# A change to a kernel

A Trainium2 kernel in raw Bass. Each change is traced through the code before it is run; then its result is given, and at the end why.

## The inputs

From the reference program:

~~~python
kernel_name = 'mk_prb_d1_jaxref_r4_5739b7'
~~~

The reference program's inputs, by name, type and shape:

~~~text
L0_attn_x: float32 [2, 4096, 256]
L0_attn_W_qkv: float32 [256, 768]
L0_attn_b_qkv: float32 [768]
L0_ffn_W_exp: float32 [256, 1024]
L0_ffn_b_exp: float32 [1024]
L0_ffn_up_weights: float32 [10, 512, 2, 2]
L0_ffn_up_bias: float32 [1024]
L0_ffn_down_weights: float32 [10, 512, 2, 2]
L0_ffn_W_con: float32 [1024, 256]
L0_ffn_b_con: float32 [256]
L0_ffn_down_bias: float32 [256]
~~~

## The kernel

This version passes the check below. Parts that the changes do not touch are left out, as marked.

~~~python
# ... lines 1 to 4 stand in the diff
BF16 = mybir.dt.bfloat16
F32R = mybir.dt.float32r
ALU = mybir.AluOpType
ACT = mybir.ActivationFunctionType
AX_X = mybir.AxisListType.X
P = 128
BANK = 512
EPS = 1e-5
HEADS = 16
class Chain:
    def __init__(self, engine, sem, done=0):
        self.engine, self.sem, self.done = engine, sem, done
    def __call__(self, instruction):
        self.done = self.done + 1
        instruction.then_inc(self.sem, 1)
        self.engine.wait_ge(self.sem, self.done)
def attention_and_butterfly_ffn(nc, x, w_qkv, b_qk_columns, b_v, w_exp, b_exp, up_planes, up_bias_columns, down_planes,
                                w_con_t, b_con, down_bias, out):
    B, N, D = x.shape
    HD = D // HEADS
    KD = D // P
    TILES = B * N // P
    CT = BANK // P
    CHUNKS = TILES // CT
    HID = w_exp.shape[1]
    HT = HID // P
    STAGES = up_planes.shape[0]
    PAIRS = HID // 2
    QB = 2048
    SUPER = B * N * HEADS // QB
    QG = QB // BANK
    QT = QB // P
    KT = N // P
# ... lines 38 to 56 stand in the diff
    out_tiles = out.rearrange("b (t p) d -> p (b t) d", p=P)
    with ExitStack() as ctx:
        before_ffn = ctx.enter_context(ExitStack())
        def sb(name, shape, dt=F32, until=ctx):
            return until.enter_context(nc.sbuf_tensor(name, shape, dt))
        def sem(name):
            return ctx.enter_context(nc.semaphore(name))
        psum = ctx.enter_context(nc.psum_tensor("psum", [P, 8, BANK], F32))
# ... lines 65 to 70 left out
        w_down_t = sb("w_down_t", [P, KD, HID])
        planes = sb("planes", [P, 2, 4, PAIRS], until=before_ffn)
# ... lines 73 to 78 stand in the diff
        wqkv = sb("wqkv", [P, KD, 3 * D], until=prepare)
        bqk = sb("bqk", [P, 2 * KD], until=prepare)
        bv = sb("bv", [P, D], until=prepare)
        btail = sb("btail", [P, 2, D], until=prepare)
        stats = sb("stats", [P, 2 * CT, 6], until=prepare)
        mv = sb("mv", [P, 2 * CT, 2], until=prepare)
        std = sb("std", [P, 2, CT], until=prepare)
        rstd = sb("rstd", [P, 2, CT], until=prepare)
        eps = sb("eps", [P, 1], until=prepare)
        wait_slot = sb("wait_slot", [P, 1], until=prepare)
        xn = sb("xn", [P, 2 * CT, D], until=prepare)
# ... lines 90 to 98 stand in the diff
                for first, part, copies in ((0, 0, 2), (2, 1, 1)):
                    src = q_dram[part:part + 1, rows, QB * half:QB * half + QB].to_broadcast([copies, HD, QB])
                    dst = q_rows[slot][lower + HD * first:lower + HD * (first + copies), :].bitcast(F32)
                    sp.dma_start(dst, src).then_inc(s_q[slot], 16)
        def load_k(sp, head, slot):
            rows = bass.ds(HD * head, HD)
            for half in range(2):
                for first, count in ((0, 2), (2, 1)):
# ... lines 107 to 112 stand in the diff
        s_x = [sem(f"x_loaded{n}") for n in range(2)]
        s_moments = sem("moments_done")
# ... lines 115 to 118 left out
        s_xt_ps = sem("xt_transposed")
        s_xt = sem("xt_copied")
# ... lines 121 to 126 stand in the diff
        s_v_out = [sem(f"v_stored{n}") for n in range(2)]
        s_xt_out = [sem(f"xt_stored{n}") for n in range(2)]
        def from_chunk(m):
# ... lines 130 to 143 stand in the diff
                nc.gpsimd.memset(ident[:, :], 0.0).then_inc(s_ident, 1)
# ... lines 145 to 153 left out
                nc.gpsimd.tensor_tensor(btail[:, 0, :], btail[:, 0, :], btail[:, 1, :], ALU.add).then_inc(s_res, 1)
# ... lines 155 to 161 left out
            def _(sp):
# ... lines 163 to 172 left out
                def step(c, i, p, before, left):
# ... lines 174 to 179 stand in the diff
                        sp.wait_ge(s_moments, 2 * CT * (c + 3))
                        sp.dma_start(y[:, bass.ds(CT * c + 4 * CT, CT), :],
                                     x_tiles[:, bass.ds(CT * c + 4 * CT, CT), :]).then_inc(s_x[p], 16)
                    b, of_row = c // (CHUNKS // B), c % (CHUNKS // B)
                    sp.wait_ge(s_xt, KD * c + KD)
                    sp.dma_start(xnt_dram[:, :, bass.ds(BANK * c, BANK)], xnt[:, KD * p:KD * p + KD, :]).then_inc(s_xt_out[p], 16)
                    for m in range(2 * KD):
                        sp.wait_ge(s_parts, 2 * KD * c + m + 1)
                        rows = bass.ds(D * b + P * (m % KD), P)
# ... lines 189 to 198 stand in the diff
                    act.wait_ge(s_moments, 2 * CT * c + 2 * CT)
# ... lines 200 to 205 left out
                for k in range(KD):
                    nc.scalar.copy(xnt[:, k, :], ps_xt[:, k, :]).then_inc(s_xt, 1)
                act.wait_ge(s_w, 16 * 5)
                def step(c, i, p, before, left):
                    def copy_next(q):
# ... lines 211 to 214 left out
                        for k in range(KD):
                            nc.scalar.copy(xnt[:, KD * q + k, :], ps_xt[:, k, :]).then_inc(s_xt, 1)
                    for m in range(2 * KD):
                        if m == KD and left > 1:
                            copy_next(1 - p)
                        act.wait_ge(s_qk_ps, 2 * KD * c + m + 1)
                        if before:
                            act.wait_ge(s_parts_out[m], 16 * c)
                        nc.scalar.activation(in_chunk_order(m, parts[:, PARTS * m, :]), from_chunk(m),
# ... lines 224 to 230 stand in the diff
                    return y[:, bass.ds(CT * c + t, 1), :].rearrange("p o d -> p (o d)")
# ... lines 232 to 255 left out
                def low_part(c, m):
                    dve.wait_ge(s_high, 2 * KD * c + m + 1)
                    high = in_chunk_order(m, parts[:, PARTS * m, :].bitcast(F32))
                    nc.vector.scalar_tensor_tensor(in_chunk_order(m, parts[:, PARTS * m + 1, :]), from_chunk(m),
                                                   bqk[:, m:m + 1], high, ALU.add, ALU.subtract).then_inc(s_parts, 1)
                def step(c, i, p, before, left):
                    if left > 2:
                        moments(c + 2, i + 1, p)
                    for m in range(KD):
# ... lines 265 to 272 stand in the diff
                        dve.wait_ge(s_v_ps, 2 * c + t + 1)
                        dst = v_sb[:, HEADS * p:HEADS * p + HEADS, 2 * HD * t:2 * HD * t + 2 * HD]
# ... lines 275 to 281 stand in the diff
                    pe.wait_ge(s_xn, CT * c + CT)
                    if not first:
                        pe.wait_ge(s_xt, KD * c)
                    for k in range(KD):
                        for t in range(CT):
                            last = nc.tensor.transpose(ps_xt[:, k, P * t:P * t + P],
                                                       xn[:, CT * p + t, P * k:P * k + P], ident[:, :])
                    last.then_inc(s_xt_ps, 1)
# ... lines 290 to 292 left out
                def step(c, i, p, before, left):
# ... lines 294 to 296 left out
                    for m in range(2 * KD):
                        if m == KD and left > 1:
                            transposes(c + 1, 1 - p)
                        for k in range(KD):
                            last = nc.tensor.matmul(ps_qk[:, m, :], wqkv[:, k, P * m:P * m + P],
                                                    xnt[:, KD * p + k, :], start=(k == 0), stop=(k == KD - 1))
                        last.then_inc(s_qk_ps, 1)
                    if before:
                        pe.wait_ge(s_v, 2 * c)
                    for t in range(CT):
                        for k in range(KD):
                            last = nc.tensor.matmul(ps_v[:, t // 2, (t % 2) * D:(t % 2) * D + D],
                                                    xnt[:, KD * p + k, P * t:P * t + P],
# ... lines 310 to 361 stand in the diff
            for p in range(2):
                engine.wait_ge(s_v_out[p], 16 * CHUNKS // 2)
                engine.wait_ge(s_xt_out[p], 16 * CHUNKS // 2)
        with nc.Block() as block:
            @block.gpsimd
            def _(pool):
                wait_for_stores(pool)
                nc.gpsimd.memset(probs[0:MAX_PARTS, 0, :], 1.0).then_inc(s_ones, 1)
                ones = Chain(pool, s_set)
                ones(nc.gpsimd.memset(v_cols[:, :, HD:HD + 1], 1.0))
                ones(nc.gpsimd.memset(v_cols[:, :, HD + 1:VW], 0.0))
                chain = Chain(pool, s_fold)
                chain(nc.gpsimd.memset(w_up[:, 2, :], 0.0))
# ... lines 375 to 419 stand in the diff
                sp.wait_ge(s_ones, 1)
                for slot in range(2):
# ... lines 422 to 472 stand in the diff
                    nc.vector.tensor_copy(neg_parts[:, 0:QT], neg_max[:, :]).then_inc(s_fin, 1)
                def low_part(m):
# ... lines 475 to 628 stand in the diff
        xn_low = sb("xn_low", [P, 2 * KD, BANK], F32R)
        gelus = sb("gelus", [P, 2, BANK])
        hidden_high = sb("hidden_high", [P, HT, BANK], F32R)
        hidden_low = sb("hidden_low", [P, HT, BANK], F32R)
# ... lines 633 to 671 left out
                def step(c, p, more=True):
                    if more:
                        sp.wait_ge(s_xp, c + 1)
                        load(c + 2, p)
                    sp.wait_ge(s_d, c + 1)
                    tiles = bass.ds(CT * c, CT)
                    sp.dma_start(out_tiles[:, tiles, :], y[:, tiles, :]).then_inc(s_out, 16)
# ... lines 679 to 727 left out
                def step(c, i, p, first):
                    up(c, i, p, first)
                    down(c, p, first)
# ... lines 731 to 737 left out
                def step(c, i, p, first):
                    for m in range(HT):
                        act.wait_ge(s_h_ps, HT * c + m + 1)
                        if not first or m >= 2:
                            act.wait_ge(s_h_low, HT * c + m - 1)
                        nc.scalar.activation(gelus[:, m % 2, :], ps_h[:, m % 4, :], ACT.Gelu,
                                             bias=bias_up[:, 1, m:m + 1]).then_inc(s_h, 1)
                        act.wait_ge(s_h, HT * c + m + 1)
                        nc.scalar.copy(hidden_high[:, m, :], gelus[:, m % 2, :]).then_inc(s_h_high, 1)
# ... lines 747 to 776 left out
                def step(c, i, p, left):
                    for m in range(HT):
                        dve.wait_ge(s_h_high, HT * c + m + 1)
                        nc.vector.tensor_tensor(hidden_low[:, m, :], gelus[:, m % 2, :], hidden_high[:, m, :].bitcast(F32),
                                                ALU.subtract).then_inc(s_h_low, 1)
                    if left > 1:
                        split_xn(c + 1, i + p, 1 - p)
                    dve.wait_ge(s_d_ps, c + 1)
                    tiles = y[:, bass.ds(CT * c, CT), :]
                    nc.vector.tensor_tensor(tiles, ps_d[:, :, 0:D], tiles, ALU.add).then_inc(s_d, 1)
# ... lines 787 to 791 left out
def kernel(L0_attn_x, L0_attn_W_qkv, L0_attn_b_qkv, L0_ffn_W_exp, L0_ffn_b_exp, L0_ffn_up_weights, L0_ffn_up_bias,
# ... lines 793 to 800 left out
    D = L0_attn_x.shape[-1]
# ... lines 802 to 812 left out
    for name, a in data.items():
        a = np.ascontiguousarray(a)
        arrays[f"in_{name}"] = a
        args.append(nc.dram_tensor(f"in_{name}", a.shape, mybir.dt.from_np(a.dtype), kind="ExternalInput").ap())
# ... lines 817 to 821 left out
~~~

## The check

Each version is built for the chip and then run in the instruction-level simulator with its race detector on. The run must end, and the outputs must be finite and agree with the reference within bounds. A version can fail by a data race, a semaphore race, a deadlock, NaN or inf, wrong values, a read of memory that it has not written, or a refusal by the build. The simulator fills memory that was never written with NaN and refuses most reads of bytes that still belong to an earlier tile.

## Change 1, to the kernel above

~~~diff
--- before.py
+++ after.py
@@ -1,4 +1,5 @@
 from contextlib import ExitStack
+from itertools import accumulate
 import concourse.bass as bass
 from concourse import mybir
 F32 = mybir.dt.float32
@@ -38,19 +39,22 @@
     PARTS = 2
     ROWS = 3 * HD
     VW = 32
-    REGIONS = QT * N // (2 * BANK)
     MAX_PARTS = 2
     HALF_N = N // 2
     HALF_P = P // 2
     UNITS = KT // 2
     EXPS = QG * KT
-    ITEMS = REGIONS + 1
-    TURN_POS = 4
-    AHEAD = 14
-    BEHIND = 4
-    LEAD = 6
+    PIECES = N // BANK
+    TILES_ALL = SUPER * QT
+    UNITS_ALL = SUPER * UNITS
+    TURN_TILE = 2
+    AHEAD = QT + 5
+    COLUMNS = PIECES - 1
+    WEIGHT_OPS = 36
+    LOWEST = -3.4e38
     q_dram = nc.dram_tensor("q_parts", [PARTS, B * D, N], F32, kind="Internal").ap()
     k_dram = nc.dram_tensor("k_parts", [PARTS, B * D, N], F32, kind="Internal").ap()
+    diff_dram = nc.dram_tensor("k_difference_parts", [PARTS, B * D, BANK], F32, kind="Internal").ap()
     v_dram = nc.dram_tensor("v_columns", [B * HEADS, P, KT, HD], F32, kind="Internal").ap()
     xnt_dram = nc.dram_tensor("xn_transposed", [P, KD, B * N], F32, kind="Internal").ap()
     x_tiles = x.rearrange("b (t p) d -> p (b t) d", p=P)
@@ -73,6 +77,7 @@
         fold = sb("fold", [P, 3, PAIRS], until=before_ffn)
         q_rows = [sb("q_rows0", [P, QB], F32R, until=before_ffn)]
         k_rows = [sb("k_rows0", [P, HALF_N], F32R, until=before_ffn)]
+        k_diff = [sb("k_diff0", [P, BANK], F32R, until=before_ffn)]
         prepare = ctx.enter_context(ExitStack())
         def row(vector, n=P):
             return vector.rearrange("(a d) -> a d", a=1).to_broadcast([n, vector.shape[0]])
@@ -90,9 +95,11 @@
         xnt = sb("xnt", [P, 2 * KD, BANK], until=prepare)
         v_sb = sb("v_sb", [P, 2 * HEADS, CT * HD], until=prepare)
         parts = sb("parts", [P, 2 * KD * PARTS, BANK], F32R, until=prepare)
+        k_kept = sb("k_kept", [P, KD, BANK], until=prepare)
+        diff_parts = sb("diff_parts", [P, KD * PARTS, BANK], F32R, until=prepare)
         s_q = [sem(f"q_rows_loaded{n}") for n in range(4)]
         s_k = [sem(f"k_rows_loaded{n}") for n in range(2)]
-        LOADS = 4
+        LOADS, K_LOADS = 4, 6
         def load_q(sp, head, half, slot):
             rows = bass.ds(HD * head, HD)
             for lower in (0, HALF_P):
@@ -107,6 +114,10 @@
                     src = k_dram[0:count, rows, HALF_N * half:HALF_N * half + HALF_N]
                     lower = HALF_P * half + HD * first
                     sp.dma_start(k_rows[slot][lower:lower + HD * count, :].bitcast(F32), src).then_inc(s_k[slot], 16)
+            for first, count in ((0, 2), (2, 1)):
+                lower = HALF_P + HD * first
+                sp.dma_start(k_diff[slot][lower:lower + HD * count, :].bitcast(F32), diff_dram[0:count, rows, :])\
+                  .then_inc(s_k[slot], 16)
         ps_xt, ps_qk, ps_v = psum[:, 0:2, :], psum[:, 2:6, :], psum[:, 6:8, :]
         s_w = sem("weights_loaded")
         s_ident = sem("ident_made")
@@ -121,6 +132,11 @@
         s_qk_ps = sem("qk_multiplied")
         s_high = sem("high_part_done")
         s_parts = sem("parts_done")
+        s_kept = sem("k_kept")
+        s_diff = sem("k_difference_done")
+        s_diff_high = sem("k_difference_high_part")
+        s_diff_low = sem("k_difference_split")
+        s_diff_out = sem("k_difference_stored")
         s_v_ps = sem("v_multiplied")
         s_v = sem("v_done")
         s_parts_out = [sem(f"parts_stored{n}") for n in range(2 * KD)]
@@ -130,14 +146,11 @@
             return ps_qk[:, m, :].rearrange("p (k t) -> p k t", t=QT) if m < KD else ps_qk[:, m, :]
         def in_chunk_order(m, dst):
             return dst.rearrange("p (t k) -> p k t", t=QT) if m < KD else dst
-        def chunk_loop(engine, step):
-            for p in range(2):
-                step(p, 0, p, p, CHUNKS - p)
-            with engine.Fori(1, CHUNKS // 2 - 2) as i:
-                for p in range(2):
-                    step(2 * i + p, i, p, 2, CHUNKS)
-            for c in range(CHUNKS - 4, CHUNKS):
-                step(c, c // 2, c % 2, 2, CHUNKS - c)
+        def chunk_loop(step):
+            for c in range(CHUNKS):
+                step(c, c // 2, c % 2, min(c, 2), CHUNKS - c)
+        IN_ROW = CHUNKS // B
+        DIFF_FROM, DIFF_TO = IN_ROW - 2, IN_ROW - 1
         with nc.Block() as block:
             @block.gpsimd
             def _(pool):
@@ -174,6 +187,7 @@
                     if left == 4:
                         for m in range(2 * KD):
                             sp.wait_ge(s_parts_out[m], 16 * (CHUNKS // B))
+                        sp.wait_ge(s_diff_out, 16 * KD)
                         load_k(sp, 0, 0)
                         load_q(sp, 0, 0, 0)
                     if left > 4:
@@ -189,10 +203,16 @@
                         dst = (q_dram if m < KD else k_dram)[:, rows, bass.ds(BANK * of_row, BANK)]
                         sp.dma_start(dst.rearrange("n r k -> r n k"), parts[:, PARTS * m:PARTS * m + PARTS, :].bitcast(F32))\
                           .then_inc(s_parts_out[m], 16)
+                    if of_row == DIFF_TO:
+                        for k in range(KD):
+                            sp.wait_ge(s_diff_low, KD * b + k + 1)
+                            rows = bass.ds(D * b + P * k, P)
+                            sp.dma_start(diff_dram[:, rows, :].rearrange("n r k -> r n k"),
+                                         diff_parts[:, PARTS * k:PARTS * k + PARTS, :].bitcast(F32)).then_inc(s_diff_out, 16)
                     sp.wait_ge(s_v, 2 * c + 2)
                     dst = v_dram[bass.ds(HEADS * b, HEADS), :, bass.ds(CT * of_row, CT), :].rearrange("h p t d -> p h (t d)")
                     sp.dma_start(dst, v_sb[:, HEADS * p:HEADS * p + HEADS, :]).then_inc(s_v_out[p], 16)
-                chunk_loop(sp, step)
+                chunk_loop(step)
             @block.scalar
             def _(act):
                 def deviation(c, p):
@@ -224,7 +244,14 @@
                                              ACT.Identity, bias=bqk[:, m:m + 1]).then_inc(s_high, 1)
                     if left > 2:
                         deviation(c + 2, p)
-                chunk_loop(act, step)
+                    b, of_row = c // IN_ROW, c % IN_ROW
+                    if of_row == DIFF_TO:
+                        for k in range(KD):
+                            act.wait_ge(s_diff, KD * b + k + 1)
+                            if b > 0:
+                                act.wait_ge(s_diff_out, 16 * KD * b)
+                            nc.scalar.copy(diff_parts[:, PARTS * k, :], k_kept[:, k, :]).then_inc(s_diff_high, 1)
+                chunk_loop(step)
             @block.vector
             def _(dve):
                 def x_tile(c, t):
@@ -265,8 +292,22 @@
                         low_part(c, m)
                     if left > 2:
                         normalise(c + 2, p)
+                    b, of_row = c // IN_ROW, c % IN_ROW
                     for m in range(KD, 2 * KD):
+                        k = m - KD
+                        if of_row == DIFF_FROM:
+                            dve.wait_ge(s_qk_ps, 2 * KD * c + m + 1)
+                            nc.vector.tensor_copy(k_kept[:, k, :], ps_qk[:, m, :]).then_inc(s_kept, 1)
+                        if of_row == DIFF_TO:
+                            dve.wait_ge(s_qk_ps, 2 * KD * c + m + 1)
+                            dve.wait_ge(s_kept, KD * b + k + 1)
+                            nc.vector.tensor_tensor(k_kept[:, k, :], k_kept[:, k, :], ps_qk[:, m, :], ALU.subtract).then_inc(s_diff, 1)
                         low_part(c, m)
+                    if of_row == DIFF_TO:
+                        for k in range(KD):
+                            dve.wait_ge(s_diff_high, KD * b + k + 1)
+                            nc.vector.tensor_tensor(diff_parts[:, PARTS * k + 1, :], k_kept[:, k, :],
+                                                    diff_parts[:, PARTS * k, :].bitcast(F32), ALU.subtract).then_inc(s_diff_low, 1)
                     if before > 1:
                         dve.wait_ge(s_v_out[p], 16 * i)
                     for t in range(2):
@@ -275,7 +316,7 @@
                         nc.vector.tensor_tensor(dst.rearrange("p h (t d) -> p t h d", d=HD),
                                                 ps_v[:, t, :].rearrange("p (t h d) -> p t h d", t=2, d=HD), bv_pair, ALU.add)\
                           .then_inc(s_v, 1)
-                chunk_loop(dve, step)
+                chunk_loop(step)
             @block.tensor
             def _(pe):
                 def transposes(c, p, first=False):
@@ -310,52 +351,65 @@
                                                     wqkv[:, k, 2 * D:3 * D], start=(k == 0), stop=(k == KD - 1))
                         if t % 2:
                             last.then_inc(s_v_ps, 1)
-                chunk_loop(pe, step)
+                chunk_loop(step)
         prepare.close()
         probs = sb("probs", [P, 4, QG * BANK], until=before_ffn)
         v_cols = sb("v_cols", [P, 2 * KT, VW], until=before_ffn)
         q_rows += [sb(f"q_rows{n}", [P, QB], F32R, until=before_ffn) for n in range(1, 4)]
         k_rows += [sb("k_rows1", [P, HALF_N], F32R, until=before_ffn)]
+        k_diff += [sb("k_diff1", [P, BANK], F32R, until=before_ffn)]
         o_t = sb("o_t", [P, QT, VW], until=before_ffn)
-        maxima = sb("maxima", [P, 2, REGIONS], until=before_ffn)
+        maxima = sb("maxima", [P, 2, QT * COLUMNS], until=before_ffn)
         neg_max = sb("neg_max", [P, QT], until=before_ffn)
         neg_parts = sb("neg_parts", [P, MAX_PARTS * QT], BF16, until=before_ffn)
         neg_rows = sb("neg_rows", [MAX_PARTS * QT, P], F32R, until=before_ffn)
         recip = sb("recip", [P, QT], until=before_ffn)
-        ps_max = [psum[:, 0:2, :], psum[:, 2:4, :]]
-        ps_s = psum[:, 4:7, :]
+        spill = sb("spill", [P, 2, BANK], until=before_ffn)
+        merged = sb("merged", [P, BANK], BF16, until=before_ffn)
+        ps_s = psum[:, 0:4, :]
+        ps_max = psum[:, 4:7, :]
         ps_o = psum[:, 7, :]
-        def score_bank(c, e):
-            return (EXPS * c + e) % 3
-        def taken_back(c, e):
-            return 2 if c == 0 and e < 2 else 3
-        def item(m, pos):
-            return ITEMS * m + pos - 1
-        def slot_of(m, pos):
-            return (m + pos + 1) % 2
-        def region_at(pos):
-            return pos if pos < TURN_POS else pos - 1
+        PIECE = [(1, 0), (1, 1), (0, 0), (1, 2), (0, 1), (0, 2), (1, 3), (0, 3)]
+        DIFFERENCE, MERGED = 3, 6
+        SCORE = [(r // 2 % 2, 2 * (r // 4) + r % 2) for r in range(2 * QG)]
+        LAST_OF_HALF = [max(r for r in range(2 * QG) if SCORE[r][0] == h) for h in range(2)]
+        use_of, by_vector, by_scalar = {}, [], []
+        def use(what, vector):
+            use_of[what] = len(by_vector)
+            by_vector.append(int(vector))
+            by_scalar.append(int(not vector))
+        use((0, DIFFERENCE), False)
+        for n in range(TILES_ALL + TURN_TILE + 1):
+            if n % QT == TURN_TILE and n > QT:
+                use(("neg", n // QT - 1), True)
+            for j in range(PIECES if n < TILES_ALL else 0):
+                if j != DIFFERENCE:
+                    use((n, j), True)
+                elif n + 1 < TILES_ALL:
+                    use((n + 1, j), False)
+        vector_uses, scalar_uses = list(accumulate(by_vector)), list(accumulate(by_scalar))
+        def region(n):
+            return ps_max[:, n % 3, :]
         s_ones = sem("k_ones_made")
         s_ones_in = sem("k_ones_in_place")
         s_vc = [sem(f"v_cols_loaded{n}") for n in range(2)]
         s_set = sem("constants_set")
         s_region = sem("region_multiplied")
-        s_region_free = sem("region_slot_free")
+        s_region_free = sem("region_reduced")
+        s_diff_ps = sem("difference_multiplied")
+        s_spilled = sem("difference_rectified")
         s_fin = sem("maxima_finished")
         s_neg_in = sem("neg_rows_in_place")
         s_score = sem("scores_multiplied")
         s_exp = sem("exps_done")
         s_pv = sem("probs_used")
         s_o_free = sem("sums_transposed")
-        s_evac = sem("sums_taken")
+        s_recip = sem("sums_inverted")
+        s_evac = sem("sums_added")
         s_plane = [sem(f"planes_loaded{n}") for n in range(2)]
         s_wld = sem("ffn_weights_loaded")
         s_fold = sem("pool_chain")
         FIN = 3
-        EVAC = 3
-        def superblocks(engine, step):
-            for s in range(SUPER):
-                step(s, s % 4, s // 4, s >= SUPER - 4)
         def wait_for_stores(engine):
             for m in range(2 * KD):
                 engine.wait_ge(s_parts_out[m], 16 * CHUNKS)
@@ -375,45 +429,66 @@
                 pool.dma_start(w_up[:, 0:KD, :], w_exp.rearrange("(k p) n -> p k n", p=P)).then_inc(s_wld, 16)
                 pool.dma_start(w_up[0:1, 2, :], row(b_exp, 1)).then_inc(s_wld, 16)
                 pool.dma_start(w_down_t[:, :, :], w_con_t.rearrange("(k p) n -> p k n", p=P)).then_inc(s_wld, 16)
-                pool.wait_ge(s_wld, 48)
                 turns = [(w_up, 3, up_planes, s) for s in range(STAGES)]
                 turns += [(w_down_t, KD, down_planes, s) for s in reversed(range(STAGES))]
+                rows_of_turns = [(n, r) for n, turn in enumerate(turns) for r in range(turn[1])]
+                mult, add = ALU.mult, ALU.add
                 def load_planes(n):
                     _, _, src, s = turns[n]
                     flat = src[s].rearrange("a b k -> (a b k)")
                     pool.dma_start(planes[:, n % 2, :, :].rearrange("p a k -> p (a k)"), row(flat)).then_inc(s_plane[n % 2], 16)
+                def fold_weights(k):
+                    n, r = rows_of_turns[k // 6]
+                    w, _, _, s = turns[n]
+                    stride, down = 2 ** s, w is w_down_t
+                    pair = w[:, :, :].rearrange("p r (n two s) -> p r n two s", two=2, s=stride)
+                    a, b = pair[:, r, :, 0, :], pair[:, r, :, 1, :]
+                    def plane(to, of):
+                        index = 2 * of + to if down else 2 * to + of
+                        return planes[:, n % 2, index, :].rearrange("p (n s) -> p n s", s=stride)
+                    def tmp(q):
+                        return fold[:, q, :].rearrange("p (n s) -> p n s", s=stride)
+                    if k % 6 == 0:
+                        if r == 0:
+                            if n + 1 < len(turns):
+                                load_planes(n + 1)
+                            if n == 0:
+                                pool.wait_ge(s_wld, 48)
+                            pool.wait_ge(s_plane[n % 2], 16 * (n // 2 + 1))
+                        nc.gpsimd.tensor_tensor(tmp(0), a, plane(0, 0), mult).then_inc(s_fold, 1)
+                        chain.done += 1
+                    if k % 6 == 1:
+                        nc.gpsimd.tensor_tensor(tmp(1), b, plane(0, 1), mult).then_inc(s_fold, 1)
+                        chain.done += 1
+                    if k % 6 == 2:
+                        chain(nc.gpsimd.tensor_tensor(tmp(2), a, plane(1, 0), mult))
+                    if k % 6 == 3:
+                        chain(nc.gpsimd.tensor_tensor(a, tmp(0), tmp(1), add))
+                    if k % 6 == 4:
+                        chain(nc.gpsimd.tensor_tensor(tmp(0), b, plane(1, 1), mult))
+                    if k % 6 == 5:
+                        chain(nc.gpsimd.tensor_tensor(b, tmp(2), tmp(0), add))
+                def scale_and_add(s):
+                    pool.wait_ge(s_recip, s + 1)
+                    dims = o_t[:, :, 0:HD]
+                    chain(nc.gpsimd.tensor_tensor(dims, dims, recip[:, :].unsqueeze(2).to_broadcast([P, QT, HD]), ALU.mult))
+                    dst = y[:, s:s + 1, :].rearrange("p o (t d) -> p (o t) d", d=HD)
+                    nc.gpsimd.tensor_tensor(dst, dst, dims, ALU.add).then_inc(s_evac, 1)
                 load_planes(0)
-                for n, (w, rows, _, s) in enumerate(turns):
-                    if n + 1 < len(turns):
-                        load_planes(n + 1)
-                    pool.wait_ge(s_plane[n % 2], 16 * (n // 2 + 1))
-                    stride = 2 ** s
-                    pair = w[:, :, :].rearrange("p r (n two s) -> p r n two s", two=2, s=stride)
-                    down = w is w_down_t
-                    for r in range(rows):
-                        a, b = pair[:, r, :, 0, :], pair[:, r, :, 1, :]
-                        def plane(to, of):
-                            index = 2 * of + to if down else 2 * to + of
-                            return planes[:, n % 2, index, :].rearrange("p (n s) -> p n s", s=stride)
-                        def tmp(q):
-                            return fold[:, q, :].rearrange("p (n s) -> p n s", s=stride)
-                        mult, add = ALU.mult, ALU.add
-                        nc.gpsimd.tensor_tensor(tmp(0), a, plane(0, 0), mult).then_inc(s_fold, 1)
-                        nc.gpsimd.tensor_tensor(tmp(1), b, plane(0, 1), mult).then_inc(s_fold, 1)
-                        chain.done += 2
-                        chain(nc.gpsimd.tensor_tensor(tmp(2), a, plane(1, 0), mult))
-                        chain(nc.gpsimd.tensor_tensor(a, tmp(0), tmp(1), add))
-                        chain(nc.gpsimd.tensor_tensor(tmp(0), b, plane(1, 1), mult))
-                        chain(nc.gpsimd.tensor_tensor(b, tmp(2), tmp(0), add))
+                for s in range(SUPER):
+                    for k in range(WEIGHT_OPS * s, min(WEIGHT_OPS * s + WEIGHT_OPS, 6 * len(rows_of_turns))):
+                        fold_weights(k)
+                    scale_and_add(s)
+                pool.wait_ge(s_evac, SUPER)
             @block.sync
             def _(sp):
                 def load_v(n, slot):
                     src = v_dram[bass.ds(n, 1), :, :, :].rearrange("o p t d -> (o p) t d")
                     sp.dma_start(v_cols[:, KT * slot:KT * slot + KT, 0:HD], src).then_inc(s_vc[slot], 16)
-                def place_neg(n, slot, pos=TURN_POS):
-                    sp.wait_ge(s_region_free, item(n + 1, pos) + 3)
+                def place_neg(m):
+                    sp.wait_ge(s_region_free, vector_uses[use_of["neg", m]])
                     for lower in (0, HALF_P):
-                        dst = q_rows[slot][lower + ROWS:lower + ROWS + MAX_PARTS, :].bitcast(F32)
+                        dst = q_rows[m % 4][lower + ROWS:lower + ROWS + MAX_PARTS, :].bitcast(F32)
                         sp.dma_start(dst, neg_rows[:, :].bitcast(F32)).then_inc(s_neg_in, 16)
                 wait_for_stores(sp)
                 load_q(sp, 0, 1, 1)
@@ -422,51 +497,77 @@
                     for lower in (0, HALF_P):
                         dst = k_rows[slot][lower + ROWS:lower + ROWS + MAX_PARTS, :].bitcast(F32)
                         sp.dma_start(dst, probs[0:MAX_PARTS, 0, :]).then_inc(s_ones_in, 16)
+                sp.wait_ge(s_set, 2)
                 load_v(0, 0)
-                place_neg(0, 0)
-                def step(s, c, i, last):
-                    head = 2 * i + c // 2 + 1
-                    more = not (last and c >= 2)
-                    sp.wait_ge(s_exp, EXPS * s + 4)
+                place_neg(0)
+                for s in range(SUPER):
+                    head, more = s // 2 + 1, s + 2 < SUPER
+                    if s > 0:
+                        sp.wait_ge(s_exp, EXPS * s)
                     if more:
-                        load_q(sp, head, c % 2, (c + 2) % 4)
-                    if more and c % 2 == 0:
-                        load_k(sp, head, (c // 2 + 1) % 2)
-                        sp.wait_ge(s_pv, KT * s + 4)
-                        load_v(head, (c // 2 + 1) % 2)
-                    if not (last and c == 3):
-                        place_neg(s + 1, (c + 1) % 4, 0 if last and c == 2 else TURN_POS)
-                superblocks(sp, step)
+                        load_q(sp, head, s % 2, (s + 2) % 4)
+                    if more and s % 2 == 0:
+                        load_k(sp, head, head % 2)
+                        if s > 0:
+                            sp.wait_ge(s_pv, KT * s)
+                        load_v(head, head % 2)
+                    if s + 1 < SUPER:
+                        place_neg(s + 1)
                 sp.wait_ge(s_neg_in, 2 * 16 * SUPER)
+                sp.wait_ge(s_ones_in, 16 * 4)
                 for n in range(4):
                     sp.wait_ge(s_q[n], 16 * LOADS * SUPER // 4)
                 for n in range(2):
-                    sp.wait_ge(s_k[n], 16 * LOADS * SUPER // 4)
+                    sp.wait_ge(s_k[n], 16 * K_LOADS * SUPER // 4)
                     sp.wait_ge(s_vc[n], 16 * SUPER // 4)
             @block.scalar
             def _(act):
-                def step(s, c, i, last):
-                    for u in range(UNITS):
-                        for g in range(QG):
-                            for half in range(2):
-                                e = 2 * QG * u + 2 * g + half
-                                if g == 0:
-                                    act.wait_ge(s_pv, KT * s + 2 * u + half + 1)
-                                act.wait_ge(s_score, EXPS * s + e + 1)
-                                nc.scalar.activation(probs[:, (2 * u + half) % 4, BANK * g:BANK * g + BANK],
-                                                     ps_s[:, score_bank(c, e), :], ACT.Exp).then_inc(s_exp, 1)
-                superblocks(act, step)
+                def exp(u, r):
+                    half, g = SCORE[r]
+                    if g == 0 and u >= 2:
+                        act.wait_ge(s_pv, 2 * (u - 2) + half + 1)
+                    act.wait_ge(s_score, 2 * QG * u + r + 1)
+                    nc.scalar.activation(probs[:, 2 * (u % 2) + half, BANK * g:BANK * g + BANK],
+                                         ps_s[:, r % 4, :], ACT.Exp).then_inc(s_exp, 1)
+                def rectify(n):
+                    act.wait_ge(s_diff_ps, n + 1)
+                    if n >= 2:
+                        act.wait_ge(s_region_free, vector_uses[use_of[n - 2, MERGED]])
+                    nc.scalar.activation(spill[:, n % 2, :], region(use_of[n, DIFFERENCE]), ACT.Relu).then_inc(s_spilled, 1)
+                for n in range(AHEAD):
+                    rectify(n)
+                act.wait_ge(s_ones_in, 16 * 4)
+                for r in range(QG):
+                    exp(0, r)
+                rectify(AHEAD)
+                for r in range(QG, 2 * QG):
+                    exp(0, r)
+                for u in range(UNITS_ALL):
+                    if u + 1 < UNITS_ALL:
+                        for r in range(QG):
+                            exp(u + 1, r)
+                    if u + AHEAD + 1 < TILES_ALL:
+                        rectify(u + AHEAD + 1)
+                    if u + 1 < UNITS_ALL:
+                        for r in range(QG, 2 * QG):
+                            exp(u + 1, r)
             @block.vector
             def _(dve):
-                for n, (signal, count) in enumerate(((s_region_free, 2), (s_exp, 4), (s_pv, 4), (s_o_free, 1), (s_evac, 1))):
-                    nc.vector.memset(recip[:, n:n + 1], 0.0).then_inc(signal, count)
-                def reduce_region(n, number, slot, parity):
-                    dve.wait_ge(s_region, number + 1)
-                    nc.vector.tensor_reduce(maxima[:, parity, n:n + 1], ps_max[slot].rearrange("p a b -> p (a b)"),
-                                            axis=AX_X, op=ALU.max).then_inc(s_region_free, 1)
-                def negate(m, number, parity):
-                    dve.wait_ge(s_region_free, number + 3)
-                    nc.vector.tensor_reduce(neg_max[:, :], maxima[:, parity, :].rearrange("p (t r) -> p t r", t=QT),
+                def reduce_piece(n, j):
+                    use = use_of[n, j]
+                    column = COLUMNS * (n % QT) + j - (j > DIFFERENCE)
+                    largest = maxima[:, n // QT % 2, column:column + 1]
+                    if j == MERGED:
+                        dve.wait_ge(s_spilled, n + 1)
+                        dve.wait_ge(s_region, vector_uses[use])
+                        nc.vector.tensor_tensor_reduce(merged[:, :], region(use), spill[:, n % 2, :], 1.0, LOWEST,
+                                                       ALU.add, ALU.max, accum_out=largest).then_inc(s_region_free, 1)
+                    else:
+                        dve.wait_ge(s_region, vector_uses[use])
+                        nc.vector.tensor_reduce(largest, region(use), axis=AX_X, op=ALU.max).then_inc(s_region_free, 1)
+                def negate(m):
+                    dve.wait_ge(s_region_free, vector_uses[use_of[QT * m + QT - 1, PIECES - 1]])
+                    nc.vector.tensor_reduce(neg_max[:, :], maxima[:, m % 2, :].rearrange("p (t r) -> p t r", t=QT),
                                             axis=AX_X, op=ALU.max, negate=True).then_inc(s_fin, 1)
                 def high_part(m):
                     dve.wait_ge(s_fin, FIN * m + 1)
@@ -475,154 +576,130 @@
                     dve.wait_ge(s_fin, FIN * m + 2)
                     nc.vector.tensor_tensor(neg_parts[:, QT:2 * QT], neg_max[:, :], neg_parts[:, 0:QT],
                                             ALU.subtract).then_inc(s_fin, 1)
-                def copy_rows(m, number, slot, first=False):
-                    if not first:
+                def copy_rows(m):
+                    use = use_of["neg", m]
+                    if m > 0:
                         dve.wait_ge(s_neg_in, 2 * 16 * m)
-                    dve.wait_ge(s_region, number + 1)
-                    turned = ps_max[slot][0:MAX_PARTS * QT, 0, 0:P // 2].bitcast(BF16)
+                    dve.wait_ge(s_region, vector_uses[use])
+                    turned = region(use)[0:MAX_PARTS * QT, 0:P // 2].bitcast(BF16)
                     nc.vector.tensor_copy(neg_rows[:, :], turned).then_inc(s_region_free, 1)
-                def handle(m, even, pos, first=False):
-                    if pos == TURN_POS:
-                        copy_rows(m - 1, item(m, pos), slot_of(even, pos), first)
-                    else:
-                        reduce_region(region_at(pos), item(m, pos), slot_of(even, pos), even)
-                    if pos == 0:
-                        negate(m - 1, item(m, 0) - 1, 1 - even)
-                    if pos == 1:
-                        high_part(m - 1)
-                    if pos == 2:
-                        low_part(m - 1)
                 def turn(s):
-                    dve.wait_ge(s_pv, KT * s + KT + 4)
-                    dve.wait_ge(s_evac, EVAC * s + 1)
+                    dve.wait_ge(s_pv, KT * s + KT)
+                    if s > 0:
+                        dve.wait_ge(s_evac, s)
                     nc.vector.transpose(o_t[:, :, :].rearrange("p t v -> p (t v)"), ps_o).then_inc(s_o_free, 1)
                 def invert(s):
-                    dve.wait_ge(s_o_free, s + 2)
-                    nc.vector.reciprocal(recip[:, :], o_t[:, :, HD]).then_inc(s_evac, 1)
-                def scale(s):
-                    dve.wait_ge(s_evac, EVAC * s + 2)
-                    dims = o_t[:, :, 0:HD]
-                    nc.vector.tensor_tensor(dims, dims, recip[:, :].unsqueeze(2).to_broadcast([P, QT, HD]), ALU.mult)\
-                      .then_inc(s_evac, 1)
-                def add(s):
-                    dve.wait_ge(s_evac, EVAC * s + 3)
-                    dst = y[:, bass.ds(s, 1), :].rearrange("p o (t d) -> p (o t) d", d=HD)
-                    nc.vector.tensor_tensor(dst, dst, o_t[:, :, 0:HD], ALU.add).then_inc(s_evac, 1)
-                for n in range(REGIONS):
-                    reduce_region(n, n, n % 2, 0)
-                for pos in range(AHEAD + BEHIND):
-                    handle(1, 1, pos, first=True)
-                def step(s, c, i, last):
-                    for r in range(ITEMS):
-                        d, pos = divmod(AHEAD + BEHIND + r, ITEMS)
-                        to = c + 1 + d
-                        if not last or to < 4:
-                            handle(s + 1 + d, to % 2, pos)
-                        elif to == 4 and r == ITEMS - BEHIND - 2:
-                            m = SUPER - 1
-                            negate(m, item(SUPER, 0) - 1, 1)
-                            high_part(m)
-                            low_part(m)
-                            copy_rows(m, item(SUPER, 0), slot_of(0, 0))
-                        if r == ITEMS - BEHIND - 1:
-                            turn(s)
-                        if r == ITEMS - BEHIND:
-                            invert(s)
-                        if r == ITEMS - BEHIND + 1:
-                            scale(s)
-                        if r == ITEMS - BEHIND + 2:
-                            add(s)
-                superblocks(dve, step)
+                    dve.wait_ge(s_o_free, s + 1)
+                    nc.vector.reciprocal(recip[:, :], o_t[:, :, HD]).then_inc(s_recip, 1)
+                for n in range(TILES_ALL + AHEAD + 1):
+                    m, t = divmod(n, QT)
+                    s, u = divmod(n - AHEAD, QT)
+                    if m > 0 and t == TURN_TILE and m <= SUPER:
+                        copy_rows(m - 1)
+                    for j in range(PIECES):
+                        if n < TILES_ALL and j != DIFFERENCE:
+                            reduce_piece(n, j)
+                        if 0 < m <= SUPER and t == 1:
+                            if j == 1:
+                                negate(m - 1)
+                            if j == 2:
+                                high_part(m - 1)
+                            if j == 4:
+                                low_part(m - 1)
+                        if s > 0 and u == 0 and j == 1:
+                            invert(s - 1)
+                    if s >= 0 and u == QT - 1:
+                        turn(s)
             @block.tensor
             def _(pe):
-                def region_half(c, pos, slot, half):
-                    t, keys = region_at(pos) // 4, region_at(pos) % 4 * BANK
-                    lower = HALF_P * half
-                    return nc.tensor.matmul(ps_max[slot][:, half, :], q_rows[c][lower:lower + ROWS, P * t:P * t + P],
-                                            k_rows[c // 2][lower:lower + ROWS, keys:keys + BANK], start=True, stop=True)
-                def neg_to_rows(m, number, slot):
+                def free_region(use):
+                    if use >= 3 and by_vector[use - 3]:
+                        pe.wait_ge(s_region_free, vector_uses[use - 3])
+                    if use >= 3 and by_scalar[use - 3]:
+                        pe.wait_ge(s_spilled, scalar_uses[use - 3])
+                def piece(n, j):
+                    if j == DIFFERENCE:
+                        n += 1
+                    if n >= TILES_ALL:
+                        return
+                    m, t = divmod(n, QT)
+                    if t == 0 and j == DIFFERENCE:
+                        pe.wait_ge(s_q[m % 4], 16 * LOADS * (m // 4 + 1))
+                        pe.wait_ge(s_k[m // 2 % 2], 16 * K_LOADS * (m // 4 + 1))
+                    half, chunk = PIECE[j]
+                    lower, at = HALF_P * half, m // 2 % 2
+                    keys = k_diff[at] if j == DIFFERENCE else k_rows[at][:, BANK * chunk:BANK * chunk + BANK]
+                    free_region(use_of[n, j])
+                    nc.tensor.matmul(region(use_of[n, j]), q_rows[m % 4][lower:lower + ROWS, P * t:P * t + P],
+                                     keys[lower:lower + ROWS, :], start=True, stop=True)\
+                      .then_inc(s_diff_ps if j == DIFFERENCE else s_region, 1)
+                def neg_to_rows(m):
+                    use = use_of["neg", m]
                     pe.wait_ge(s_fin, FIN * (m + 1))
-                    pe.wait_ge(s_region_free, number + 1)
-                    turned = ps_max[slot][0:MAX_PARTS * QT, 0, 0:P // 2].bitcast(BF16)
+                    free_region(use)
+                    turned = region(use)[0:MAX_PARTS * QT, 0:P // 2].bitcast(BF16)
                     nc.tensor.transpose(turned, neg_parts[:, :], ident_bf[:, :]).then_inc(s_region, 1)
-                def score(s, c, e, first=False):
-                    u, g, half = e // (2 * QG), e // 2 % QG, e % 2
-                    if e == 0:
+                def score(u, r):
+                    if u >= UNITS_ALL:
+                        return
+                    s, e = u // UNITS, 2 * QG * u + r
+                    half, g = SCORE[r]
+                    if u % UNITS == 0 and r == 0:
                         pe.wait_ge(s_neg_in, 2 * 16 * (s + 1))
-                    if not first or e > 2:
-                        pe.wait_ge(s_exp, EXPS * s + e - taken_back(c, e) + 1 + 4)
-                    lower = HALF_P * half
-                    nc.tensor.matmul(ps_s[:, score_bank(c, e), :],
-                                     k_rows[c // 2][lower:lower + ROWS + MAX_PARTS, P * u:P * u + P],
-                                     q_rows[c][lower:lower + ROWS + MAX_PARTS, BANK * g:BANK * g + BANK],
+                    if e >= 4:
+                        pe.wait_ge(s_exp, e - 3)
+                    lower, key = HALF_P * half, P * (u % UNITS)
+                    nc.tensor.matmul(ps_s[:, r % 4, :], k_rows[s // 2 % 2][lower:lower + ROWS + MAX_PARTS, key:key + P],
+                                     q_rows[s % 4][lower:lower + ROWS + MAX_PARTS, BANK * g:BANK * g + BANK],
                                      start=True, stop=True).then_inc(s_score, 1)
-                def sums(s, c, u, half):
-                    if u == 0 and half == 0:
-                        pe.wait_ge(s_o_free, s + 1)
-                    pe.wait_ge(s_exp, EXPS * s + 2 * QG * u + 2 * QG - 1 + half + 4)
+                def sums(u, half):
+                    s, at = divmod(u, UNITS)
+                    head = s // 2
+                    if at == 0 and half == 0:
+                        if s > 0:
+                            pe.wait_ge(s_o_free, s)
+                        pe.wait_ge(s_vc[head % 2], 16 * (head // 2 + 1))
+                    pe.wait_ge(s_exp, 2 * QG * u + LAST_OF_HALF[half] + 1)
                     for g in range(QG):
-                        last = nc.tensor.matmul(ps_o[VW * g:VW * g + VW, :], v_cols[:, KT * (c // 2) + UNITS * half + u, :],
-                                                probs[:, (2 * u + half) % 4, BANK * g:BANK * g + BANK],
-                                                start=(u == 0 and half == 0), stop=(u == UNITS - 1 and half == 1))
+                        last = nc.tensor.matmul(ps_o[VW * g:VW * g + VW, :], v_cols[:, KT * (head % 2) + UNITS * half + at, :],
+                                                probs[:, 2 * (u % 2) + half, BANK * g:BANK * g + BANK],
+                                                start=(at == 0 and half == 0), stop=(at == UNITS - 1 and half == 1))
                     last.then_inc(s_pv, 1)
-                pe.wait_ge(s_k[0], 16 * LOADS)
-                pe.wait_ge(s_q[0], 16 * LOADS)
-                for n in range(REGIONS):
-                    pe.wait_ge(s_region_free, n + 1)
-                    pos = n if n < TURN_POS else n + 1
-                    region_half(0, pos, n % 2, 0)
-                    region_half(0, pos, n % 2, 1).then_inc(s_region, 1)
-                pe.wait_ge(s_q[1], 16 * LOADS)
-                for pos in range(AHEAD):
-                    number, slot = item(1, pos), slot_of(1, pos)
-                    if pos == TURN_POS:
-                        neg_to_rows(0, number, slot)
-                    else:
-                        pe.wait_ge(s_region_free, number + 1)
-                        region_half(1, pos, slot, 0)
-                        region_half(1, pos, slot, 1).then_inc(s_region, 1)
-                    if pos == AHEAD - 4:
+                piece(-1, DIFFERENCE)
+                for n in range(AHEAD):
+                    if n == QT + TURN_TILE:
+                        neg_to_rows(0)
+                    for j in range(PIECES):
+                        piece(n, j)
+                    if n == AHEAD - 2:
                         pe.wait_ge(s_ones_in, 16 * 4)
-                        for e in range(3):
-                            score(0, 0, e, first=True)
+                        for r in range(QG):
+                            score(0, r)
+                for r in range(QG, 2 * QG):
+                    score(0, r)
                 pe.wait_ge(s_set, 2)
-                for e in range(3, LEAD):
-                    score(0, 0, e, first=True)
-                def step(s, c, i, last):
-                    if c % 2 == 0:
-                        pe.wait_ge(s_vc[c // 2], 16 * (i + 1))
-                    done = 0
-                    for k in range(REGIONS):
-                        d, pos = divmod(AHEAD + done, ITEMS)
-                        to = c + 1 + d
-                        if pos == TURN_POS and not (last and to >= 4):
-                            neg_to_rows(s + d, item(s + 1 + d, pos), slot_of(to, pos))
-                            done += 1
-                            pos += 1
-                        if last and to == 4 and k == REGIONS - 6:
-                            neg_to_rows(SUPER - 1, item(SUPER, 0), slot_of(0, 0))
-                        region = not (last and to >= 4)
-                        done += 1
-                        e = 2 * k + LEAD
-                        s1, c1, e1 = (s, c, e) if e < EXPS else (s + 1, (c + 1) % 4, e - EXPS)
-                        more = e < EXPS or not (last and c == 3)
-                        if more:
-                            score(s1, c1, e1)
-                        if region:
-                            if d == 1 and pos == 0:
-                                pe.wait_ge(s_q[to % 4], 16 * LOADS * (i + 1 + to // 4))
-                                pe.wait_ge(s_k[to // 2 % 2], 16 * LOADS * (i + 1 + to // 4))
-                            number, slot = item(s + 1 + d, pos), slot_of(to, pos)
-                            pe.wait_ge(s_region_free, number + 1)
-                            region_half(to % 4, pos, slot, 1)
-                            region_half(to % 4, pos, slot, 0).then_inc(s_region, 1)
-                        if more:
-                            score(s1, c1, e1 + 1)
-                        if k % 4 == 1:
-                            sums(s, c, k // 4, 0)
-                        if k % 4 == 3:
-                            sums(s, c, k // 4, 1)
-                superblocks(pe, step)
+                for u in range(UNITS_ALL):
+                    n = u + AHEAD
+                    if n % QT == TURN_TILE and n // QT <= SUPER:
+                        neg_to_rows(n // QT - 1)
+                    piece(n, 0)
+                    score(u + 1, 0)
+                    piece(n, 1)
+                    score(u + 1, 1)
+                    score(u + 1, 2)
+                    piece(n, 2)
+                    score(u + 1, 3)
+                    sums(u, 0)
+                    piece(n, 3)
+                    piece(n, 4)
+                    score(u + 1, 4)
+                    score(u + 1, 5)
+                    piece(n, 5)
+                    score(u + 1, 6)
+                    score(u + 1, 7)
+                    piece(n, 6)
+                    piece(n, 7)
+                    sums(u, 1)
         before_ffn.close()
         xnt2 = sb("xnt2", [P, 2 * KD, BANK])
         xn_high = sb("xn_high", [P, 2 * KD, BANK], F32R)
~~~

### Trace

1. The hunks in order.
- Constants: PIECES, COLUMNS, AHEAD, WEIGHT_OPS, LOWEST replace the REGIONS set, and a DRAM tensor `diff_dram` is added.
- SBUF: `k_diff`, `k_kept`, `diff_parts`, `spill` and `merged` are added.
- `load_k` gains two DMAs reading `diff_dram`, with K_LOADS = 6.
- `chunk_loop` is unrolled.
- Preparation: SP, ACT and DVE build, split and store the key difference, with five new semaphores.
- Attention: `ps_s` takes banks 0-3, `ps_max` banks 4-6 as a ring of three, `ps_o` stays in bank 7. Use tables, `rectify`, the merged reduce and a Pool `scale_and_add` are new.

2. Shapes. `PIECE` has eight entries, two halves of four chunks, so N = 4096. `ps_xt` with KD banks gives KD = 2, D = 256, HD = 16. The `left == 4` step waits for a whole row's stores, so B is at least 2. With B = 2, CHUNKS = 16, IN_ROW = 8, SUPER = 64, QT = UNITS = 16, AHEAD = 21, and the difference is built at c = 6/7 and c = 14/15.

3. Does the algebra give a maximum? Piece 3 is (1, 2) and piece 6 is (1, 3), row chunks 6 and 7. `k_kept` becomes k6 - k7. The bias cancels. Relu(q(k6-k7)) + q k7 = max(q k6, q k7), which the reduce with ALU.max takes. Columns j = 0..2 map to 0..2 and j = 4..7 to 3..6, seven per tile. The values hold.

4. The difference on DVE and ACT. For c = 7, DVE writes `k_kept`, increments `s_diff`; ACT waits `act.wait_ge(s_diff, KD * b + k + 1)` and copies; DVE waits `s_diff_high` before the low part. At c = 14 the overwrite of `k_kept` follows ACT's c = 7 reads through that same wait. For b = 1 ACT also waits `s_diff_out` at 32, both stores of b = 0, before reusing `diff_parts`; DVE inherits it through `s_diff_high`. Each subtract has only one PSUM input. No cycle appears: ACT's deviation precedes its diff copies and DVE's normalise precedes its wait.

5. PSUM reads at c = 6, m = 2. DVE does `dve.wait_ge(s_qk_ps, ...)` then `tensor_copy(k_kept[:, k, :], ps_qk[:, m, :])`. ACT after its own `s_qk_ps` wait does `nc.scalar.activation(..., from_chunk(m), ...)` on the same bank 4, all quadrants. Formerly DVE reached this bank only after `dve.wait_ge(s_high, ...)` inside `low_part`. The new read stands before `low_part`, so nothing orders the two. The Trainium skill's PSUM page counts VectorE and ScalarE reads of one bank and quadrant at once as a collision, read against read included. At c = 7 the subtract does the same. This is one finding; the simulator's treatment of two reads is not shown.

6. The diff stores. SP at c = 7 waits `s_diff_low` 1 and 2, and starts two DMAs adding 16 each to `s_diff_out`; at c = 15 two more, for a final 64. Who waits?
- `sp.wait_ge(s_diff_out, 16 * KD)` at c = 12 asks for 32: batch 0 only.
- ACT at b = 1 asks for `16 * KD * b` = 32: batch 0 only.
- `wait_for_stores` asks for `s_parts_out`, `s_v_out` and `s_xt_out`, and nothing else.
No printed line asks for 64.

7. Who touches those bytes next? `load_k` for heads 16 and up reads `diff_dram[0:count, rows, :]` with rows at HD * head >= 256, exactly batch 1. It is issued at s = 30 and later by SP, after `s_exp` waits. Those waits descend from Q, K and V loads of other stores, never from the b = 1 diff stores. Could the SP queue order them? The Trainium skill's DMA page says that a DMA reading what an earlier one wrote needs its completion semaphore, even on the same queue. Hence a DRAM write and read are unordered on every schedule, however far apart in time.

8. The SBUF side. `prepare.close()` releases `diff_parts`, which those stores still read. It lies near 53-61 KiB into the released space; probs 32, v_cols 8 and three q_rows of 8 KiB put `q_rows2`/`q_rows3` over it. `load_q` writes those slots without any wait on the stores. The same missing 32 counts leave this pair unordered too.

9. Attention, ring of three. PE's issue order of pieces equals the `use` order: at n the j = 3 slot carries tile n + 1. `free_region` waits the DVE or ACT count of use - 3. DVE waits `s_region` by vector count, ACT `s_diff_ps` by tile. `rectify(n)` waits the merged reduce of n - 2 before reusing `spill[n % 2]`. The counts agree.

10. Deadlock. Prologue: PE issues tiles 0..20 with differences up to 21; `neg_to_rows(0)` at n = 18 needs `s_fin` 3, set by DVE in tile 17. Scores follow tile 19 and wait `s_neg_in` 32, placed by SP after neg 0. In step u the difference for u + 22 is issued after score(u + 1, 3) and before score(u + 1, 4), matching ACT's order. `turn(s)` follows DVE's tile 16s + 36, the tile PE issues in the unit with the last `sums`; PE's next `sums` waits `s_o_free` s + 1. At the end n = 1024 + 2 turns superblock 63 at u = 1005, before its scores at 1008. The order is consistent.

11. Pool. Six steps per row, 36 per superblock; the pair at k % 6 = 0, 1 is waited by the chain at 2. `scale_and_add` waits `s_recip`, and DVE's next `turn` waits `s_evac`, so `o_t` and `recip` are guarded. Pool touches SBUF only. `merged` is bf16 but its accumulator column is fp32; a builder objection is not evident.

12. Weighing. The b = 1 stores without a completion wait are certain on every schedule, in DRAM and in reused SBUF. The bank collision between ACT and DVE is a second fault of the same class, met earlier in time if reported. The arithmetic and the semaphore cycles hold. The forecast is a data race; the remaining chance rests on the detector treating one issuing queue as ordered and allowing two readers of a bank.

Verdict before the run: it fails with a data race (chance of passing: 12 in 100).

### Result

The version failed with a data race.

~~~text
PsumBankConflict: PSUM bank conflict (core 0): Activation READ(psum) and the earlier DVE READ(psum) both use PSUM bank 4, partitions 0-31, and nothing orders them: the earlier instruction is DVE instruction #317 and engine Activation is only synchronized with DVE instructions through #312.
Prior Instruction I-1167 : DVE TensorCopy wait:S[qk_multiplied]>=59 out=[dt.float32@k_kept_set:[[1024, 128], [1, 512]]] in=[dt.float32@psum_set+2048:[[4096, 128], [1, 512]]]  update:S[k_kept]++1
Current Instruction I-627 : ACT Activation wait:S[parts_stored2]>=224 out=[dt.float32r@parts_set+2048:[[4096, 128], [1, 512]]] in=[dt.float32@psum_set+2048:[[4096, 128], [1, 512]], dt.float32@bqk_set+2:[[4, 128], [1, 1]], 1, 0] func=ActivationFunctionType.Identity  update:S[high_part_done]++1
~~~

## Trying a fix

Step 5 found this fault. The message shows it at c = 14, m = 2: `qk_multiplied` 59 is 4·14 + 3, `parts_stored2` 224 is 16·14. Both difference reads need `s_high`, before `low_part` signals. Steps 6 to 8 found the uncounted `s_diff_out`; `wait_for_stores` must ask 64.

~~~diff
--- before.py
+++ after.py
@@ -297,8 +297,8 @@
                         k = m - KD
                         if of_row == DIFF_FROM:
-                            dve.wait_ge(s_qk_ps, 2 * KD * c + m + 1)
+                            dve.wait_ge(s_high, 2 * KD * c + m + 1)
                             nc.vector.tensor_copy(k_kept[:, k, :], ps_qk[:, m, :]).then_inc(s_kept, 1)
                         if of_row == DIFF_TO:
-                            dve.wait_ge(s_qk_ps, 2 * KD * c + m + 1)
+                            dve.wait_ge(s_high, 2 * KD * c + m + 1)
                             dve.wait_ge(s_kept, KD * b + k + 1)
                             nc.vector.tensor_tensor(k_kept[:, k, :], k_kept[:, k, :], ps_qk[:, m, :], ALU.subtract).then_inc(s_diff, 1)
@@ -417,4 +417,5 @@
                 engine.wait_ge(s_v_out[p], 16 * CHUNKS // 2)
                 engine.wait_ge(s_xt_out[p], 16 * CHUNKS // 2)
+            engine.wait_ge(s_diff_out, 16 * KD * B)
         with nc.Block() as block:
             @block.gpsimd
~~~

DVE now reads each bank only after ACT has finished with it, and still before `low_part` increments `s_parts`. `low_part` already asks for the same `s_high` count, so no new cycle arises. The 64 counts on `s_diff_out` cover all four stores before SBUF is reused and `diff_dram` is read. The remaining risk is a fault in the attention block, which the failed run may never have reached. Chance of passing: 77 in 100.

The patched version passed the check.

The run confirms the patch as a whole, not on a chip. The `s_high` waits cure the bank conflict and give up only DVE reading a bank before ACT finishes. The `s_diff_out` hunk was not tested alone. Against "uncounted": `sp.wait_ge(s_diff_out, 16 * KD)` and ACT's wait count 32 of the 64. "Must ask 64" is not shown: the failed run reported a conflict of chunk 14, which comes before chunk 15's difference stores, and another wait may already order those stores, as told below. "Before SBUF is reused and `diff_dram` is read" leaves out head 0's `load_k` at chunk 12, which the older wait for 32 covers.

## Why change 1 failed

The deciding rule stands in the message: two engines on one bank and quadrant with nothing ordering them conflict, two reads included; by the Trainium skill's PSUM page they collide when they are there at the same time. Before the change, as printed, DVE in the preparation read these banks only in `low_part`, behind its `s_high` wait. A chip would be harmed where the two reads overlap, since colliding reads raise `PSUM_COLLISION` and mostly return wrong data.

The trace in hindsight. Step 5 decided it, naming the bank, both instructions and the missing `s_high` wait. Its claim that nothing orders the two holds for chunk 14, but likely not for the chunk 6 it names, nor for chunk 7. There `left > 2` holds: ACT calls `deviation(c + 2, p)` after all its activations of the chunk, and DVE calls `normalise(c + 2, p)` before the new reads. If `normalise` waits for that deviation, which rests on left-out lines, the reads are ordered. Chunks 14 and 15 skip both calls. The result settles step 5's doubt about the simulator: two engines' unordered reads of one bank and quadrant are refused.

Steps 6 to 8 name a second gap, which the patched version closes with a wait for 64. No run reported it. Steps 7, 8 and 12 claim too much when they call these pairs unordered. By the DMA page that step 7 names, an increment lands after every earlier write from the same SDMA engine. SP issues chunk 15's store of `v_sb` after the diff stores, all of them span 128 partitions and so likely 16 engines, and `wait_for_stores` waits for that store's count. That wait may therefore supply the order, though the page names a DMA's own completion semaphore as the order to rely on. Step 8's overlap assumes stacked allocation, which is not printed. The pass also ends step 11's doubt about the bf16 `merged`, as far as the build and the simulator go.

To carry over. When an engine gains a new read of a PSUM bank, check that it is ordered against every other engine's access to that bank and quadrant, reads included; waiting for the matmul that filled the bank does not order two readers. Check the last iterations separately, where a skipped step may take an order away.
